# A change to a kernel

A Trainium2 kernel in raw Bass. Each change is traced through the code before it is run; then its result is given, and at the end why.

## The inputs

From the reference program:

~~~python
kernel_name = 'mk_adj_resnorm_d4_adj_r2_2a14a9'
~~~

The reference program's inputs, by name, type and shape:

~~~text
x: float32 [16, 512, 64]
adj: float32 [16, 512, 512]
nodemask: bool [16, 512]
L0_gnn_W1: float32 [64, 128]
L0_gnn_b1: float32 [128]
L0_gnn_W2: float32 [128, 64]
L0_gnn_b2: float32 [64]
L1_gnn_kernel: float32 [64, 64]
L2_gnn_gamma: float32 [64]
L2_gnn_beta: float32 [64]
L2_gnn_W: float32 [64, 64]
L2_gnn_b: float32 [64]
L3_gnn_W1: float32 [64, 64]
L3_gnn_b1: float32 [64]
L3_gnn_W2: float32 [64, 64]
L3_gnn_b2: float32 [64]
L3_gnn_W_ih: float32 [192, 64]
L3_gnn_b_ih: float32 [192]
L3_gnn_W_hh: float32 [192, 64]
L3_gnn_b_hh: float32 [192]
~~~

## The kernel

This version passes the check below. Parts that the changes do not touch are left out, as marked.

~~~python
from contextlib import ExitStack
import concourse.bass as bass
from concourse import mybir
ALU = mybir.AluOpType
ACT = mybir.ActivationFunctionType
DT = mybir.dt
F32, F16, BF16, U16, I16, I32, U8 = DT.float32, DT.float16, DT.bfloat16, DT.uint16, DT.int16, DT.int32, DT.uint8
B, N, C, H = 16, 512, 64, 128
P = 128
NT = N // P
PAIRS = B // 2
G = 16
# ... lines 13 to 18 left out
EPS = 1e-5
SLOTS = 4
# ... lines 21 to 34 left out
ROW_GROUP = (1, 1, 3, 3, 0, 0, 2, 2)
# ... lines 36 to 40 left out
def fields(t):
    at, views = 0, {}
# ... lines 43 to 71 left out
def hold(eng, sem, value, passed):
    eng.wait_ge(sem, value)
    eng.sem_inc(passed, 1)
def half(g, h):
    return [(q, g * SLOTS + q, g) for q in range(h * SLOTS // 2, (h + 1) * SLOTS // 2)]
# ... lines 77 to 89 left out
def build(nc, x_in, adj_in, mask_in, w0a, b0a, w0b, b0b, k1, gamma, beta, w2, b2,
          w3a, b3a, w3b, b3b, w_ih, b_ih, w_hh, b_hh, out):
    ctx = ExitStack()
    with ctx:
        def sb(name, shape, dt):
            return ctx.enter_context(nc.sbuf_tensor(name, shape, dt))
        def sem(name):
            return ctx.enter_context(nc.semaphore(name))
        parts_d = nc.dram_tensor("parts_d", [2, B, C, N], F16, kind="Internal").ap()
        adjt_d = nc.dram_tensor("adjt_d", [B, P, NT, N], BF16, kind="Internal").ap()
        xt_d = nc.dram_tensor("xt_d", [B, C, N], F32, kind="Internal").ap()
        consts_d = nc.dram_tensor("consts_d", [P, CONSTS], F32, kind="Internal").ap()
        x_all = sb("x_all", [P, NT, B, C], F32)
        ident = sb("ident", [P, P], F32)
# ... lines 104 to 108 left out
        stage_w = sb("stage_w", [P, 5, C], F32)
        ones_row = sb("ones_row", [1, P], F32)
# ... lines 111 to 114 left out
        b0b_s = sb("b0b_s", [1, C], F32)
        k1_s = sb("k1_s", [C, C], F32)
# ... lines 117 to 131 stand in the diff
            rows = [bank_ctx.enter_context(nc.psum_tensor(f"rows{i}", [P, 512], F32)) for i in range(2)]
            found_bank = bank_ctx.enter_context(nc.psum_tensor("found_bank", [P, 512], F32))
        ring = [ring_pair[:, i, :] for i in range(2)]
# ... lines 135 to 141 stand in the diff
                return sort_ctx.enter_context(nc.sbuf_tensor(name, shape, dt))
            keys = [ss(f"keys{n}", [P, PAIRS, N], F32) for n in range(2)]
            parts = ss("parts", [P, 3, PAIRS, N], F16)
            steps, size = [], 0
            for p, r, d in comparators(N):
                m = sum(1 for i in range(r, N, 2 * p) if i + p + d <= N)
                steps.append((p, r, d, m, size))
                size += PAIRS * m * p
            swapped = ss("swapped", [P, -(-size // 4) * 4], U8)
            swap = ss("swap", [P, 2, PAIRS * N // 2], F16)
# ... lines 152 to 158 left out
            stage = parts[:, :, :, :].rearrange("p s a n -> p (s a n)").bitcast(F32)
# ... lines 160 to 168 left out
        def sb(name, shape, dt):
            return first_ctx.enter_context(nc.sbuf_tensor(name, shape, dt))
# ... lines 171 to 227 left out
        first_ctx.close()
        sb = outer
# ... lines 230 to 252 stand in the diff
        last_dev = sb("last_dev", [P, B, NT], F32)
        names = """x_loaded w_loaded const cdone xT_ps xT_ev step_done stay_done swap_ready swap_used parts_ready
            parts_out rank_ready rankT_ps rankT_ev mask_ready mT_ps adj_loaded adjb_ready adjT_ps adjT_ev adj_out
            first_picked size_picked sums_ps sums_ev perm_made twos_done stage_ready stage_out consts_in neighT_ready nb_ps middle_ready apart_ready cnt_ps drop_ready rs_ps kept_made kept_ready nv_ps nv_read member_ready cw_ps cw_ev
# ... lines 257 to 263 stand in the diff
        fine_in = [sem(f"fine_in{n}") for n in range(4)]
        adjs_in = [sem(f"adjs_in{q}") for q in range(SLOTS)]
        block = ctx.enter_context(nc.Block())
        flat = "p a b -> p (a b)"
        nb, en, f1, f2, s1, s2 = (small[:, n, :] for n in range(6))
        def xb(b):
            return x_all[:, :, b, :]
# ... lines 271 to 275 left out
        def _(sp):
            for t in range(0, NT, 2):
# ... lines 278 to 292 stand in the diff
                    sp.dma_start(w0a_s[32 * q + 16 * h:32 * q + 16 * h + 16, :], w0a[at:at + 16, :]).then_inc(S["w_loaded"], 16)
            sp.wait_ge(S["stage_ready"], 1)
            sp.dma_start(consts_d, stage[:, 0:CONSTS]).then_inc(S["stage_out"], 16)
            sp.wait_ge(S["xT_ev"], PAIRS)
            for h in range(2):
                sp.dma_start(xt_d.rearrange("(a h) c n -> h c a n", h=2)[h], keys[0][C * h:C * h + C]).then_inc(S["xt_out"], 16)
            sp.wait_ge(S["span_ready"], 1)
            sp.wait_ge(S["unspan_clear"], 1)
            for h in range(2):
                for g8 in range(GROUPS):
                    for i in range(2):
                        to, at = sum_rows(g8) + 16 * i + 4 * (g8 % 4), C * h + 32 * i + 4 * g8
                        sp.dma_start(unspan[to:to + 4, :, h], span_of[at:at + 4, :]).then_inc(S["unspan_in"], 16)
            for s in range(2):
                sp.wait_ge(S["parts_ready"], s + 1)
                for h in range(2):
                    sp.dma_start(parts_d[s].rearrange("(a h) c n -> h c a n", h=2)[h], parts[C * h:C * h + C, s]).then_inc(S["parts_out"], 16)
            def load_adj(b):
                sp.dma_start(adj_f[:, :, :], adj_in[b].rearrange("(t p) n -> p t n", p=P)).then_inc(S["adj_loaded"], 16)
            sp.wait_ge(S["parts_out"], 64)
            load_adj(0)
            sp.dma_start(consts[:, :], consts_d).then_inc(S["consts_in"], 16)
            def fine_part(g8, n, s, lo, hi):
                slots_of = fine_rows[:, :, :].rearrange("p (q s e) n -> p q s e n", s=2, e=2)
                row, to = s * C + 8 * g8, 32 * ROW_GROUP[g8] + 8 * n
                return sp.dma_start(slots_of[to:to + 8, lo:hi, s, ROW_SLOT[g8], :], fine_t[row:row + 8, n, lo:hi, :])
            def place_fine(l):
                hold(sp, S["idxT_ev"], TURNS * l + 1, S["sp_passed"])
                if l == 0:
                    sp.wait_ge(S["cdone"], 4)
# ... lines 323 to 338 left out
            def store_adj(b):
                hold(sp, S["adjT_ev"], NT * b + NT, S["sp_passed"])
                sp.dma_start(adjt_d[b], neigh_t[:, :, :]).then_inc(S["adj_out"], 16)
            def body(b, l, d):
# ... lines 343 to 350 left out
                if d is not None:
# ... lines 352 to 354 left out
                    sp.dma_start(adj_l[:, :, :], adjt_d[d]).then_inc(S["adjl_in"], 16)
                    sp.dma_start(x_t[:, :], xt_d[d]).then_inc(S["x_t_in"], 16)
                if b is not None and b + 1 < B:
                    hold(sp, S["mask_used"], NT * b + NT, S["sp_passed"])
# ... lines 359 to 361 left out
            sp.wait_ge(S["cdone"], 3)
            for b in range(B):
                body(b, b - 1 if b else None, b - 2 if b > 1 else None)
# ... lines 365 to 376 stand in the diff
            sp.wait_ge(S["out_done"], 64)
        @block.gpsimd
        def _(g):
# ... lines 380 to 385 left out
            made(g.memset(ident[:, :], 0.0))
# ... lines 387 to 422 left out
        def _(pe):
            mm, tp = nc.tensor.matmul, nc.tensor.transpose
# ... lines 425 to 509 left out
            def spread(l, u):
                k, g8 = unit(u)
                at = P * (g8 % 4)
                to, behind = spread_bank(l, u)
# ... lines 514 to 519 left out
            def away(l, u):
# ... lines 521 to 532 left out
                mm(rows[u % 2][:, :], sel_f[r:r + 32, :], fine_rows[r:r + 32, 2 * k + ROW_SLOT[g8], :], start=True, stop=False,
                   tile_position=(r, 0), skip_group_check=True)
            def lookup(l, u):
# ... lines 536 to 539 left out
                for h in range(2):
                    for s in range(2):
                        ins = mm(rows[u % 2][C * h:C * h + C, :], table[:, s, GROUPS * h + g8, :], hot[:, u % HOT, h, :], start=False, stop=(s == 1),
                                 skip_group_check=True)
                ins.then_inc(S["row_ps"], 1)
            def total(l, m):
# ... lines 546 to 548 left out
                for u in range(4 * m, 4 * m + 4):
                    g8 = unit(u)[1]
                    to = sum_rows(g8)
                    mm(found_bank[to:to + 32, :], sum_to[:, g8 % 4, :], prod[:, u % DEEP, :], start=(m == 0), stop=(u >= UNITS - 4),
                       skip_group_check=True).then_inc(S["found_ps"], 1)
# ... lines 554 to 603 left out
            def sum_first(b, i):
# ... lines 605 to 607 left out
                for g in range(G - 1):
                    ins = mm(first_sum.rearrange("p (k c) -> p k c", k=TAUS), identb[:, :], plane[:, :, C * g:C * g + C], start=(g == 0), stop=(g == G - 2),
                             skip_group_check=True)
# ... lines 611 to 722 left out
                region(b, b + 1 if b + 1 < B else None, l, d)
            region(None, None, B - 1, B - 2)
# ... lines 725 to 795 stand in the diff
            for t in range(1, NT, 2):
                act.dma_start(x_all[:, t], x_in.rearrange("b (t p) c -> t p b c", p=P)[t]).then_inc(S["x_loaded"], 16)
# ... lines 798 to 804 stand in the diff
            act.wait_ge(S["cdone"], 1)
            for a in range(PAIRS):
                run(perm_2[:, a], place[:, :].rearrange("q (k t) -> q t k", t=2), ACT.Copy).then_inc(S["perm_made"], 1)
            stays = 0
            for n, (p, r, d, m, at) in enumerate(steps):
                if r:
                    act.wait_ge(S["step_done"], n)
                    wait(act, S["stay_done"], stays)
                    for src, dst in zip(staying(keys[n % 2], p, d), staying(keys[1 - n % 2], p, d)):
# ... lines 814 to 816 left out
            def convert_one(b, i):
                run(adj_b[:, i, :], adj_f[:, i, :], ACT.Copy, accum_out=rowsum[:, b, i:i + 1]).then_inc(S["adjb_ready"], 1)
# ... lines 819 to 823 left out
            def keep_one(b, j):
                act.wait_ge(S["adjT_ps"], NT * b + j + 1)
                run(neigh_t[:, j, :], ring[j % 2][:, :].bitcast(BF16)[:, 0:N], ACT.Copy).then_inc(S["adjT_ev"], 1)
# ... lines 827 to 831 left out
            def apart_from(b, i):
# ... lines 833 to 836 left out
                run(apart_of[:, i % 2, :], ring[i % 2][:, :], ACT.Abs, bias=s1[:, i:i + 1]).then_inc(S["apart_ready"], 1)
# ... lines 838 to 866 left out
            def chunk(b, i, n):
# ... lines 868 to 874 left out
                at = slice(512 * (n % 2), 512 * (n % 2) + 512)
                dst = cnt2[:, i % 2, at] if n < 2 else words[:, n // 2, at] if n < 6 else first[:, at]
# ... lines 877 to 944 left out
            def region(t, p, l, d):
# ... lines 946 to 999 left out
                if t is not None:
                    for u, k in enumerate(TURN_ORDER):
                        act.wait_ge(S["idxT_ps"], TURNS * t + u + 1)
                        if k < K:
                            run(idx_t[:, k, :], rows[u % 2][:, :].bitcast(F16)[:, 0:N], ACT.Copy).then_inc(S["idxT_ev"], 1)
                        else:
                            run(fine_t[:, 0, k - K, :], rows[u % 2][:, :].bitcast(BF16)[:, 0:N], ACT.Copy)
                            run(fine_t[:, 1, k - K, :], rows[u % 2][:, :].bitcast(BF16)[:, 0:N], ACT.Square).then_inc(S["idxT_ev"], 1)
# ... lines 1008 to 1019 left out
                region(b, b + 1 if b + 1 < B else None, l, d)
# ... lines 1021 to 1059 stand in the diff
        def _(dve):
            v = nc.vector
            tt, ts, stt = v.tensor_tensor, v.tensor_scalar, v.scalar_tensor_tensor
            count = [0]
            def did(ins):
                ins.then_inc(S["dve_chain"], 1)
                count[0] += 1
                return count[0]
            def need(n):
                if n > 0:
                    dve.wait_ge(S["dve_chain"], n)
            def then(ins):
                need(did(ins))
            def restart():
                need(count[0])
                dve.sem_clear(S["dve_chain"])
                count[0] = 0
            def tell(name):
                need(count[0])
                v.engine_nop().then_inc(S[name], 1)
# ... lines 1080 to 1455 left out
            def region(t_of, p, l, d):
# ... lines 1457 to 1524 left out
                restart()
# ... lines 1526 to 1528 left out
            for b in range(B):
                l, d = b - 1 if b else None, b - 2 if b > 1 else None
                for i in range(NT):
                    select(b, i, l)
# ... lines 1533 to 1633 stand in the diff
            then(v.reciprocal(last_dev[:, :, :], last_dev[:, :, :]))
            for i in range(NT):
                then(tt(x_all[:, i], x_all[:, i], last_mom[:, 0, :, i].unsqueeze(2).to_broadcast([P, B, C]), ALU.subtract))
                then(tt(x_all[:, i], x_all[:, i], last_dev[:, :, i].unsqueeze(2).to_broadcast([P, B, C]), ALU.mult))
                tell("tile_done")
# ... lines 1639 to 1655 left out
    for i, (shape, dtype) in enumerate(_OUTS):
# ... lines 1657 to 1661 left out
~~~

## The check

Each version is built for the chip and then run in the instruction-level simulator with its race detector on. The run must end, and the outputs must be finite and agree with the reference within bounds. A version can fail by a data race, a semaphore race, a deadlock, NaN or inf, wrong values, a read of memory that it has not written, or a refusal by the build. The simulator fills memory that was never written with NaN and refuses most reads of bytes that still belong to an earlier tile.

## Change 1, to the kernel above

~~~diff
--- before.py
+++ after.py
@@ -117,15 +117,16 @@
         rank_t = sb("rank_t", [P, NT, B, C], F16)
         span_of = sb("span_of", [P, 2, PAIRS], F32)
         unspan = sb("unspan", [P, 2, 2, PAIRS], F32)
-        gamma_s = sb("gamma_s", [C, 1], F32)
-        beta_s = sb("beta_s", [C, 1], F32)
-        w2_s = sb("w2_s", [C, C], F32)
-        b2_s = sb("b2_s", [C + 1, C], F32)
-        w3a_s = sb("w3a_s", [C, C], F32)
-        b3a_s = sb("b3a_s", [C, 1], F32)
-        w3b_s = sb("w3b_s", [C + 1, C], F32)
-        wih_s = sb("wih_s", [C + 1, 3 * C], F32)
-        whh_s = sb("whh_s", [C + 1, 3 * C], F32)
+        gamma_s = sb("gamma_s", [P, 1], F32)
+        beta_s = sb("beta_s", [P, 1], F32)
+        w2_s = sb("w2_s", [P, C], F32)
+        b2_s = sb("b2_s", [1, C], F32)
+        w3a_s = sb("w3a_s", [P, C], F32)
+        b3a_s = sb("b3a_s", [P, 1], F32)
+        w3b_s = sb("w3b_s", [P, C], F32)
+        b3b_s = sb("b3b_s", [1, C], F32)
+        bih_s = sb("bih_s", [1, 3 * C], F32)
+        bhh_s = sb("bhh_s", [1, 3 * C], F32)
         with ExitStack() as bank_ctx:
             ring_pair = bank_ctx.enter_context(nc.psum_tensor("ring", [P, 2, 512], F32))
             bcast = bank_ctx.enter_context(nc.psum_tensor("bcast", [P, 3, 512], F32))
@@ -135,7 +136,8 @@
         nb_sum = nv_sum = ring[1][:, 0:NT]
         dense_bank = bcast[:, 2, :]
         size_sum, first_sum = dense_bank[:, 0:TAUS * C], dense_bank[:, TAUS * C:2 * TAUS * C]
-        bank = [ctx.enter_context(nc.psum_tensor(f"bank{i}", [P, 2, 512], F32)) for i in range(SLOTS)]
+        bank = [ctx.enter_context(nc.psum_tensor(f"bank{i}", [P, 2, 512], F32)) for i in range(2)]
+        gates = ctx.enter_context(nc.psum_tensor("gates", [P, 4, 512], F32))
         sort_ctx = ExitStack()
         with sort_ctx:
             def ss(name, shape, dt):
@@ -230,23 +232,38 @@
         def slots(name, shape, dt):
             return [sb(f"{name}{i}", shape, dt) for i in range(SLOTS)]
         adj_s = slots("adj_s", [P, NT, N], BF16)
-        cur = slots("cur", [P, NT, C], F32)
-        cur_t = slots("cur_t", [C + 1, N], F32)
-        mid_t = slots("mid_t", [C + 1, N], F32)
-        msg_t = slots("msg_t", [C + 1, N], F32)
-        lin = slots("lin", [P, NT, C], F32)
-        scl = slots("scl", [P, NT, C], F32)
-        rest = slots("rest", [P, NT, C], F32)
-        cut = slots("cut", [P, 3, NT, C], BF16)
-        gate = slots("gate", [P, NT, 2 * C], F32)
-        cand = slots("cand", [P, NT, C], F32)
-        stat = slots("stat", [P, NT, 6], F32)
-        mom = slots("mom", [P, NT, 2], F32)
-        dev = slots("dev", [P, 2, NT], F32)
-        bn_stat = sb("bn_stat", [C, B, 6], F32)
-        bn_mom = sb("bn_mom", [C, 2], F32)
-        bn_s = sb("bn_s", [C, 4], F32)
-        w2f_s = sb("w2f_s", [C + 1, C], F32)
+        def two(name, shape, dt):
+            return [sb(f"{name}{i}", shape, dt) for i in range(2)]
+        cur = two("cur", [P, NT, 2 * C], F32)
+        cur_t = two("cur_t", [P, N], F32)
+        mid_t = two("mid_t", [P, N], F32)
+        msg_t = two("msg_t", [P, N], F32)
+        lin = two("lin", [P, NT, 2 * C], F32)
+        scl = two("scl", [P, NT, 2 * C], F32)
+        rest = two("rest", [P, NT, 2 * C], F32)
+        cut = two("cut", [P, 3, NT, 2 * C], BF16)
+        gate = two("gate", [P, NT, 2, 2 * C], F32)
+        cand = two("cand", [P, NT, 2 * C], F32)
+        stat = two("stat", [P, NT, 2, 6], F32)
+        mom = two("mom", [P, NT, 2, 2], F32)
+        dev = two("dev", [P, 2, NT, 2], F32)
+        bn_stat = sb("bn_stat", [P, PAIRS, 6], F32)
+        bn_mom = sb("bn_mom", [P, 2], F32)
+        bn_two = sb("bn_two", [P, 2], F32)
+        bn_s = sb("bn_s", [P, 4], F32)
+        stage_two = sb("stage_two", [P, 4, 2, C], F32)
+        mean_of = sb("mean_of", [P, P], F32)
+        shift_of = sb("shift_of", [P, P], F32)
+        w2_two = sb("w2_two", [P, 2 * C], F32)
+        w2f_s = sb("w2f_s", [P, 2 * C], F32)
+        w3a_two = sb("w3a_two", [P, 2 * C], F32)
+        w3b_two = sb("w3b_two", [P, 2 * C], F32)
+        wih_s = sb("wih_s", [P, 3 * C], F32)
+        whh_s = sb("whh_s", [P, 3 * C], F32)
+        b2_two = sb("b2_two", [1, 2 * C], F32)
+        b3b_two = sb("b3b_two", [1, 2 * C], F32)
+        b_gates = sb("b_gates", [1, 4 * C], F32)
+        b2f_s = sb("b2f_s", [P, 2 * C], F32)
         root = sb("root", [P, B, NT], F32)
         inv_root = sb("inv_root", [P, B, NT], F32)
         last_mom = sb("last_mom", [P, 2, B, NT], F32)
@@ -257,7 +274,7 @@
             tile_read cnt_read mask_used idx_ready idxT_ps idxT_ev table_in adjl_in bc_ps place_ps
             odd_in later_in hot_ready row_ps prod_by_act prod_by_dve found_ps nb_read sum_ev xt_out span_ready unspan_clear unspan_in x_t_in x1T_ps x1T_ev gcn_ev h_ps h_ev y_ps z_ready
             sd_ready x1_ready tr_ps split_ready g_ps dve_chain out_done sp_passed pe_passed w23_ready wT_ps
-            l1_done bT_ps bn_read bn_var bn_dev bn_shift b2f_ps w2f_ready roots2 cur_ready xt_ps xt_ev lin_ps
+            l1_done bT_ps bn_read bn_var bn_dev bn_shift b2f_ps w2f_ready bn_half bn_ps m2_ev roots2 cur_ready xt_ps xt_ev lin_ps
             cut_ready agg_ps var_ready dev_ready x3_ready ht_ps ht_ev m1_ps m1_ev m2_ps cut2_ready msg_ps msg_ev
             gate_ps rz_ready cand_ready new_ready graph_done last_var last_dev_ready tile_done""".split()
         S = {n: sem(n) for n in names}
@@ -278,15 +295,17 @@
                 sp.dma_start(x_all[:, t], x_in.rearrange("b (t p) c -> t p b c", p=P)[t]).then_inc(S["x_loaded"], 16)
             for dst, src in ((w0a_x[:, :], w0a), (b0a_s[:, :], b0a.rearrange("(h o) -> h o", o=1)), (w0b_s[:, :], w0b),
                              (b0b_s[:, :], b0b.rearrange("(o c) -> o c", o=1)), (k1_s[:, :], k1), (mask_u[:, :], mask_in),
-                             (gamma_s[:, :], gamma.rearrange("(c o) -> c o", o=1)), (beta_s[:, :], beta.rearrange("(c o) -> c o", o=1)),
-                             (w2_s[:, :], w2), (b2_s[C:C + 1, :], b2.rearrange("(o c) -> o c", o=1)), (w3a_s[:, :], w3a),
-                             (b3a_s[:, :], b3a.rearrange("(c o) -> c o", o=1)), (w3b_s[0:C, :], w3b),
-                             (w3b_s[C:C + 1, :], b3b.rearrange("(o c) -> o c", o=1)),
+                             (b2_s[:, :], b2.rearrange("(o c) -> o c", o=1)), (b3b_s[:, :], b3b.rearrange("(o c) -> o c", o=1)),
                              (stage_w[0:96, 0:2, :], w_ih.rearrange("(s p) c -> p s c", p=96)),
                              (stage_w[0:96, 2:4, :], w_hh.rearrange("(s p) c -> p s c", p=96)),
-                             (wih_s[C:C + 1, :], b_ih.rearrange("(o c) -> o c", o=1)),
-                             (whh_s[C:C + 1, :], b_hh.rearrange("(o c) -> o c", o=1))):
+                             (bih_s[:, :], b_ih.rearrange("(o c) -> o c", o=1)),
+                             (bhh_s[:, :], b_hh.rearrange("(o c) -> o c", o=1))):
                 sp.dma_start(dst, src).then_inc(S["w_loaded"], 16)
+            for g in range(2):
+                at = slice(C * g, C * g + C)
+                for dst, src in ((gamma_s, gamma.rearrange("(c o) -> c o", o=1)), (beta_s, beta.rearrange("(c o) -> c o", o=1)),
+                                 (b3a_s, b3a.rearrange("(c o) -> c o", o=1)), (w2_s, w2), (w3a_s, w3a), (w3b_s, w3b)):
+                    sp.dma_start(dst[at, :], src).then_inc(S["w_loaded"], 16)
             for q in range(4):
                 for h in range(2):
                     at = 32 * h + 16 * (q % 2)
@@ -365,12 +384,12 @@
             body(None, B - 1, B - 2)
             body(None, None, B - 1)
             sp.wait_ge(S["l1_done"], 1)
-            with sp.Fori(0, B // SLOTS) as g0:
-                b0 = g0 * SLOTS
-                for q in range(SLOTS):
-                    b = b0 + q
-                    hold(sp, S["graph_done"], b + 1, S["sp_passed"])
-                    sp.dma_start(adj_s[q][:, :, :], adjt_d[b]).then_inc(adjs_in[q], 16)
+            for a in range(PAIRS):
+                if a >= 2:
+                    sp.wait_ge(S["msg_ps"], a - 1)
+                for g in range(2):
+                    q = 2 * (a % 2) + g
+                    sp.dma_start(adj_s[q][:, :, :], adjt_d[2 * a + g]).then_inc(adjs_in[q], 16)
             for t in range(NT):
                 sp.wait_ge(S["tile_done"], t + 1)
                 sp.dma_start(out.rearrange("b (t p) c -> t p b c", p=P)[t], x_all[:, t]).then_inc(S["out_done"], 16)
@@ -725,71 +744,93 @@
             region(None, None, None, B - 1)
             pe.wait_ge(S["l1_done"], 1)
             for s in range(4):
-                ins = tp(bank[0][0:C, 0, 96 * s:96 * s + 96], stage_w[0:96, s, :], ident[0:96, 0:96])
+                ins = tp(bank[0][:, 0, 96 * s:96 * s + 96], stage_two[0:96, s, :, :].rearrange("p g c -> p (g c)"), ident[0:96, 0:96])
             ins.then_inc(S["wT_ps"], 1)
             pe.wait_ge(S["w23_ready"], 2)
-            for b in range(B):
-                if b >= 2:
-                    pe.wait_ge(S["bn_read"], b - 1)
+            def both(t, a, i):
+                return t[:, i, 2 * a:2 * a + 2, :].rearrange("p g c -> p (g c)")
+            for a in range(PAIRS):
+                if a >= 2:
+                    pe.wait_ge(S["bn_read"], a - 1)
                 for i in range(NT):
-                    ins = tp(bank[b % 2][0:C, 0, P * i:P * i + P], x_all[:, i, b, :], ident[:, :])
+                    ins = tp(bank[a % 2][:, 0, P * i:P * i + P], both(x_all, a, i), ident[:, :])
                 ins.then_inc(S["bT_ps"], 1)
+            pe.wait_ge(S["bn_half"], 1)
+            mm(gates[:, 0, 0:2], mean_of[:, :], bn_two[:, :], start=True, stop=True).then_inc(S["bn_ps"], 1)
             pe.wait_ge(S["bn_shift"], 1)
-            mm(bank[2][C:C + 1, 0, 0:C], bn_s[:, 3:4], w2_s[:, :], start=True, stop=True).then_inc(S["b2f_ps"], 1)
+            mm(gates[:, 1, 0:2 * C], shift_of[:, :], w2_two[:, :], start=True, stop=False)
+            mm(gates[:, 1, 0:2 * C], ones_row[:, :], b2_two[:, :], start=False, stop=True).then_inc(S["b2f_ps"], 1)
             pe.wait_ge(S["w2f_ready"], 1)
-            def turn(q, k, src):
-                for i in range(NT):
-                    ins = tp(bank[q][0:C, k, P * i:P * i + P], src[:, i, :], ident[:, :])
-                return ins
             def stage(new, old):
-                for q, b, g in old:
-                    hold(pe, S["x3_ready"], b + 1, S["pe_passed"])
-                    turn(q, 1, cur[q]).then_inc(S["ht_ps"], 1)
-                for q, b, g in old:
-                    hold(pe, S["ht_ev"], b + 1, S["pe_passed"])
-                    mm(bank[q][0:C, 0, :], w3a_s[:, :], cur_t[q][0:C, :], start=True, stop=True).then_inc(S["m1_ps"], 1)
-                for q, b, g in old:
-                    pe.wait_ge(S["m1_ev"], b + 1)
+                if old is not None:
+                    a, w = old, old % 2
+                    pe.wait_ge(S["x3_ready"], a + 1)
                     for i in range(NT):
-                        ins = mm(bank[q][:, 1, C * i:C * i + C], mid_t[q][:, P * i:P * i + P], w3b_s[:, :], start=True, stop=True)
+                        ins = tp(bank[1][:, 0, P * i:P * i + P], cur[w][:, i, :], ident[:, :])
+                    ins.then_inc(S["ht_ps"], 1)
+                    pe.wait_ge(S["ht_ev"], a + 1)
+                    mm(bank[1][:, 1, :], w3a_two[:, :], cur_t[w][:, :], start=True, stop=True).then_inc(S["m1_ps"], 1)
+                    pe.wait_ge(S["m1_ev"], a + 1)
+                    for i in range(NT):
+                        mm(bank[1][:, 0, P * i:P * i + P], mid_t[w][:, P * i:P * i + P], w3b_two[:, :], start=True, stop=False)
+                        ins = mm(bank[1][:, 0, P * i:P * i + P], ones_row[:, :], b3b_two[:, :], start=False, stop=True)
                     ins.then_inc(S["m2_ps"], 1)
-                for q, b, g in new:
-                    hold(pe, S["cur_ready"], b + 1, S["pe_passed"])
-                    turn(q, 0, cur[q]).then_inc(S["xt_ps"], 1)
-                for q, b, g in new:
-                    pe.wait_ge(S["xt_ev"], b + 1)
+                if new is not None:
+                    a, w = new, new % 2
                     for i in range(NT):
-                        ins = mm(bank[q][:, 1, C * i:C * i + C], cur_t[q][:, P * i:P * i + P], w2f_s[:, :], start=True, stop=True)
+                        ins = tp(bank[0][:, 0, P * i:P * i + P], both(x_all, a, i), ident[:, :])
+                    ins.then_inc(S["xt_ps"], 1)
+                    pe.wait_ge(S["xt_ev"], a + 1)
+                    for i in range(NT):
+                        ins = mm(bank[0][:, 1, P * i:P * i + P], cur_t[w][:, P * i:P * i + P], w2f_s[:, :], start=True, stop=True)
                     ins.then_inc(S["lin_ps"], 1)
-                for q, b, g in old:
-                    pe.wait_ge(S["cut2_ready"], b + 1)
+                if old is not None:
+                    a, w = old, old % 2
+                    pe.wait_ge(S["cut2_ready"], a + 1)
                     for j in range(NT):
                         for s in range(3):
-                            ins = mm(bank[q][0:C, 0, :], cut[q][:, s, j, :], adj_s[q][:, j, :], start=(j == 0 and s == 0), stop=(j == NT - 1 and s == 2))
+                            for g in range(2):
+                                ins = mm(bank[1][C * g:C * g + C, 1, :], cut[w][:, s, j, C * g:C * g + C], adj_s[2 * w + g][:, j, :],
+                                         start=(j == 0 and s == 0), stop=(j == NT - 1 and s == 2), skip_group_check=True)
                     ins.then_inc(S["msg_ps"], 1)
-                for q, b, g in new:
-                    pe.wait_ge(adjs_in[q], 16 * (g + 1))
-                    pe.wait_ge(S["cut_ready"], b + 1)
+                if new is not None:
+                    a, w = new, new % 2
+                    for g in range(2):
+                        pe.wait_ge(adjs_in[2 * w + g], 16 * (a // 2 + 1))
+                    pe.wait_ge(S["cut_ready"], a + 1)
+                    for g in range(2):
+                        for i in range(NT):
+                            to = P * i + C * g
+                            for j in range(NT):
+                                for s in range(3):
+                                    ins = mm(bank[0][:, 0, to:to + C], adj_s[2 * w + g][:, j, P * i:P * i + P], cut[w][:, s, j, C * g:C * g + C],
+                                             start=(j == 0 and s == 0), stop=(j == NT - 1 and s == 2))
+                    ins.then_inc(S["agg_ps"], 1)
+                if old is not None:
+                    a, w = old, old % 2
+                    pe.wait_ge(S["msg_ev"], a + 1)
+                    if a:
+                        pe.wait_ge(S["cand_ready"], a)
                     for i in range(NT):
-                        for j in range(NT):
-                            for s in range(3):
-                                ins = mm(bank[q][:, 0, C * i:C * i + C], adj_s[q][:, j, P * i:P * i + P], cut[q][:, s, j, :],
-                                         start=(j == 0 and s == 0), stop=(j == NT - 1 and s == 2))
-                    ins.then_inc(S["agg_ps"], 1)
-                for q, b, g in old:
-                    pe.wait_ge(S["msg_ev"], b + 1)
-                    for i in range(NT):
-                        dst = bank[q][:, i // 2, 256 * (i % 2):256 * (i % 2) + 256]
-                        mm(dst[:, 0:3 * C], msg_t[q][:, P * i:P * i + P], wih_s[:, :], start=True, stop=False, skip_group_check=True)
-                        mm(dst[:, 0:2 * C], cur_t[q][:, P * i:P * i + P], whh_s[:, 0:2 * C], start=False, stop=True, skip_group_check=True)
-                        ins = mm(dst[:, 3 * C:4 * C], cur_t[q][:, P * i:P * i + P], whh_s[:, 2 * C:3 * C], start=True, stop=True, skip_group_check=True)
+                        of = slice(P * i, P * i + P)
+                        dst = [gates[:, 2 * g + i // 2, 256 * (i % 2):256 * (i % 2) + 256] for g in range(2)]
+                        for g in range(2):
+                            mm(dst[g], ones_row[:, :], b_gates[:, :], start=True, stop=False, skip_group_check=True)
+                        for g in range(2):
+                            r = slice(C * g, C * g + C)
+                            mm(dst[g][:, 0:3 * C], msg_t[w][r, of], wih_s[r, :], start=False, stop=False, skip_group_check=True, tile_position=(C * g, 0))
+                        for g in range(2):
+                            r = slice(C * g, C * g + C)
+                            mm(dst[g][:, 0:2 * C], cur_t[w][r, of], whh_s[r, 0:2 * C], start=False, stop=True, skip_group_check=True, tile_position=(C * g, 0))
+                        for g in range(2):
+                            r = slice(C * g, C * g + C)
+                            ins = mm(dst[g][:, 3 * C:4 * C], cur_t[w][r, of], whh_s[r, 2 * C:3 * C], start=False, stop=True, skip_group_check=True,
+                                     tile_position=(C * g, 0))
                     ins.then_inc(S["gate_ps"], 1)
-            stage(half(0, 0), [])
-            stage(half(0, 1), half(0, 0))
-            with pe.Fori(1, B // SLOTS) as g0:
-                stage(half(g0, 0), half(g0 - 1, 1))
-                stage(half(g0, 1), half(g0, 0))
-            stage([], half(B // SLOTS - 1, 1))
+            stage(0, None)
+            for a in range(1, PAIRS):
+                stage(a, a - 1)
+            stage(None, PAIRS - 1)
         @block.scalar
         def _(act):
             run = nc.scalar.activation
@@ -798,7 +839,7 @@
             for a in range(PAIRS):
                 act.wait_ge(S["xT_ps"], a + 1)
                 run(keys[0][:, a, :], ring[a % 2][:, :], ACT.Copy).then_inc(S["xT_ev"], 1)
-            act.wait_ge(S["w_loaded"], 16 * 26)
+            act.wait_ge(S["w_loaded"], 16 * (12 + 12 + 8))
             run(mask_f[:, :], mask_u[:, :], ACT.Copy).then_inc(S["mask_ready"], 1)
             act.wait_ge(S["mT_ps"], 1)
             run(mask_t[:, :, :].rearrange(flat), bcast[:, 0, 0:NT * B], ACT.Copy).then_inc(S["mask_ready"], 1)
@@ -1021,39 +1062,43 @@
             region(None, None, B - 1, B - 2)
             region(None, None, None, B - 1)
             act.wait_ge(S["wT_ps"], 1)
-            run(wih_s[0:C, :], bank[0][0:C, 0, 0:3 * C], ACT.Copy).then_inc(S["w23_ready"], 1)
-            run(whh_s[0:C, :], bank[0][0:C, 0, 3 * C:6 * C], ACT.Copy).then_inc(S["w23_ready"], 1)
+            run(wih_s[:, :], bank[0][:, 0, 0:3 * C], ACT.Copy).then_inc(S["w23_ready"], 1)
+            run(whh_s[:, :], bank[0][:, 0, 3 * C:6 * C], ACT.Copy).then_inc(S["w23_ready"], 1)
             run(root[:, :, :], rowsum[:, :, :], ACT.Sqrt).then_inc(S["roots2"], 1)
             act.wait_ge(S["bn_var"], 1)
             run(bn_s[:, 1:2], bn_s[:, 0:1], ACT.Sqrt).then_inc(S["bn_dev"], 1)
             def stage(new, old):
-                for q, b, g in old:
-                    act.wait_ge(S["ht_ps"], b + 1)
-                    run(cur_t[q][0:C, :], bank[q][0:C, 1, :], ACT.Copy).then_inc(S["ht_ev"], 1)
-                for q, b, g in old:
-                    act.wait_ge(S["m1_ps"], b + 1)
-                    run(mid_t[q][0:C, :], bank[q][0:C, 0, :], ACT.Relu, bias=b3a_s[:, :]).then_inc(S["m1_ev"], 1)
-                for q, b, g in new:
-                    act.wait_ge(S["xt_ps"], b + 1)
-                    run(cur_t[q][0:C, :], bank[q][0:C, 0, :], ACT.Copy).then_inc(S["xt_ev"], 1)
-                for q, b, g in old:
-                    act.wait_ge(S["msg_ps"], b + 1)
-                    run(msg_t[q][0:C, :], bank[q][0:C, 0, :], ACT.Relu).then_inc(S["msg_ev"], 1)
-                for q, b, g in new:
-                    act.wait_ge(S["var_ready"], b + 1)
-                    run(dev[q][:, 1, :], dev[q][:, 0, :], ACT.Sqrt).then_inc(S["dev_ready"], 1)
-                for q, b, g in old:
-                    act.wait_ge(S["gate_ps"], b + 1)
-                    run(gate[q][:, :, :], bank[q][:, :, :].rearrange("p k (i n) -> p (k i) n", i=2)[:, :, 0:2 * C], ACT.Sigmoid).then_inc(S["rz_ready"], 1)
-                for q, b, g in old:
-                    act.wait_ge(S["cand_ready"], b + 1)
-                    run(cand[q][:, :, :], scl[q][:, :, :], ACT.Tanh).then_inc(S["new_ready"], 1)
-            stage(half(0, 0), [])
-            stage(half(0, 1), half(0, 0))
-            with act.Fori(1, B // SLOTS) as g0:
-                stage(half(g0, 0), half(g0 - 1, 1))
-                stage(half(g0, 1), half(g0, 0))
-            stage([], half(B // SLOTS - 1, 1))
+                if old is not None:
+                    a, w = old, old % 2
+                    act.wait_ge(S["ht_ps"], a + 1)
+                    run(cur_t[w][:, :], bank[1][:, 0, :], ACT.Copy).then_inc(S["ht_ev"], 1)
+                    act.wait_ge(S["m1_ps"], a + 1)
+                    run(mid_t[w][:, :], bank[1][:, 1, :], ACT.Relu, bias=b3a_s[:, :]).then_inc(S["m1_ev"], 1)
+                    act.wait_ge(S["m2_ps"], a + 1)
+                    run(scl[w][:, :, :].rearrange(flat), bank[1][:, 0, :], ACT.Relu).then_inc(S["m2_ev"], 1)
+                if new is not None:
+                    a, w = new, new % 2
+                    act.wait_ge(S["xt_ps"], a + 1)
+                    run(cur_t[w][:, :], bank[0][:, 0, :], ACT.Copy).then_inc(S["xt_ev"], 1)
+                if old is not None:
+                    a, w = old, old % 2
+                    act.wait_ge(S["msg_ps"], a + 1)
+                    run(msg_t[w][:, :], bank[1][:, 1, :], ACT.Relu).then_inc(S["msg_ev"], 1)
+                if new is not None:
+                    a, w = new, new % 2
+                    act.wait_ge(S["var_ready"], a + 1)
+                    run(dev[w][:, 1], dev[w][:, 0], ACT.Sqrt).then_inc(S["dev_ready"], 1)
+                if old is not None:
+                    a, w = old, old % 2
+                    act.wait_ge(S["gate_ps"], a + 1)
+                    for g in range(2):
+                        run(gate[w][:, :, g, :], gates[:, 2 * g:2 * g + 2, :].rearrange("p k (i n) -> p (k i) n", i=2)[:, :, 0:2 * C], ACT.Sigmoid).then_inc(S["rz_ready"], 1)
+                    act.wait_ge(S["cand_ready"], a + 1)
+                    run(cand[w][:, :, :].rearrange(flat), scl[w][:, :, :].rearrange(flat), ACT.Tanh).then_inc(S["new_ready"], 1)
+            stage(0, None)
+            for a in range(1, PAIRS):
+                stage(a, a - 1)
+            stage(None, PAIRS - 1)
             act.wait_ge(S["last_var"], 1)
             run(last_dev[:, :, :], last_mom[:, 1], ACT.Sqrt).then_inc(S["last_dev_ready"], 1)
         @block.vector
@@ -1533,101 +1578,130 @@
                 region(b, b + 1 if b + 1 < B else None, l, d)
             region(None, None, B - 1, B - 2)
             region(None, None, None, B - 1)
-            for q in range(SLOTS):
-                for t in (cur_t, mid_t, msg_t):
-                    did(v.memset(t[q][C:C + 1, :], 1.0))
+            def twice(t):
+                return t.unsqueeze(2).to_broadcast([P, NT, 2, C])
+            did(v.tensor_copy(stage_two[0:96], stage_w[0:96, 0:4, :].unsqueeze(2).to_broadcast([96, 4, 2, C])))
+            for g in range(2):
+                did(tt(mean_of[:, C * g:C * g + C], ident[:, 0:C], ident[:, C:2 * C], ALU.add))
+            need(count[0])
+            then(ts(mean_of[:, :], mean_of[:, :], 0.5, None, ALU.mult))
             tell("l1_done")
-            for b in range(B):
-                dve.wait_ge(S["bT_ps"], b + 1)
-                v.bn_stats(bn_stat[:, b, :], bank[b % 2][0:C, 0, :]).then_inc(S["bn_read"], 1)
-            dve.wait_ge(S["bn_read"], B)
+            for big_w in (w2_two, w3a_two, w3b_two):
+                did(v.memset(big_w[:, :], 0.0))
+            need(count[0])
+            for big_w, one_w in ((w2_two, w2_s), (w3a_two, w3a_s), (w3b_two, w3b_s)):
+                for g in range(2):
+                    did(v.tensor_copy(big_w[C * g:C * g + C, C * g:C * g + C], one_w[C * g:C * g + C, :]))
+            for g in range(2):
+                did(v.tensor_copy(b2_two[:, C * g:C * g + C], b2_s[:, :]))
+                did(v.tensor_copy(b3b_two[:, C * g:C * g + C], b3b_s[:, :]))
+            did(tt(b_gates[:, 0:2 * C], bih_s[:, 0:2 * C], bhh_s[:, 0:2 * C], ALU.add))
+            did(v.tensor_copy(b_gates[:, 2 * C:3 * C], bih_s[:, 2 * C:3 * C]))
+            did(v.tensor_copy(b_gates[:, 3 * C:4 * C], bhh_s[:, 2 * C:3 * C]))
+            for a in range(PAIRS):
+                dve.wait_ge(S["bT_ps"], a + 1)
+                v.bn_stats(bn_stat[:, a, :], bank[a % 2][:, 0, :]).then_inc(S["bn_read"], 1)
+            dve.wait_ge(S["bn_read"], PAIRS)
             then(v.bn_aggr(bn_mom[:, :], bn_stat[:, :, :].rearrange(flat)))
-            then(ts(bn_s[:, 0:1], bn_mom[:, 1:2], EPS, None, ALU.add))
+            did(v.tensor_copy(bn_two[:, 0:1], bn_mom[:, 0:1]))
+            then(tt(bn_two[:, 1:2], bn_mom[:, 0:1], bn_mom[:, 0:1], ALU.mult))
+            then(tt(bn_two[:, 1:2], bn_two[:, 1:2], bn_mom[:, 1:2], ALU.add))
+            tell("bn_half")
+            dve.wait_ge(S["bn_ps"], 1)
+            then(v.tensor_copy(bn_mom[:, :], gates[:, 0, 0:2]))
+            then(tt(bn_s[:, 0:1], bn_mom[:, 0:1], bn_mom[:, 0:1], ALU.mult))
+            then(tt(bn_s[:, 0:1], bn_mom[:, 1:2], bn_s[:, 0:1], ALU.subtract))
+            then(ts(bn_s[:, 0:1], bn_s[:, 0:1], EPS, None, ALU.add))
             tell("bn_var")
             dve.wait_ge(S["bn_dev"], 1)
             then(v.reciprocal(bn_s[:, 1:2], bn_s[:, 1:2]))
             then(tt(bn_s[:, 2:3], bn_s[:, 1:2], gamma_s[:, :], ALU.mult))
             then(tt(bn_s[:, 3:4], bn_s[:, 2:3], bn_mom[:, 0:1], ALU.mult))
             then(tt(bn_s[:, 3:4], beta_s[:, :], bn_s[:, 3:4], ALU.subtract))
+            then(v.tensor_copy(shift_of[:, :], bn_s[:, 3:4].to_broadcast([P, P])))
             tell("bn_shift")
-            did(ts(w2f_s[0:C, :], w2_s[:, :], bn_s[:, 2:3], None, ALU.mult))
-            dve.wait_ge(S["b2f_ps"], 1)
-            did(tt(w2f_s[C:C + 1, :], bank[2][C:C + 1, 0, 0:C], b2_s[C:C + 1, :], ALU.add))
+            did(ts(w2f_s[:, :], w2_two[:, :], bn_s[:, 2:3], None, ALU.mult))
             dve.wait_ge(S["roots2"], 1)
             did(v.reciprocal(inv_root[:, :, :], root[:, :, :]))
+            dve.wait_ge(S["b2f_ps"], 1)
+            did(v.tensor_copy(b2f_s[:, :], gates[:, 1, 0:2 * C]))
             tell("w2f_ready")
-            dve.wait_ge(S["w23_ready"], 2)
-            v.engine_nop().then_inc(S["graph_done"], SLOTS)
             restart()
-            def cut3(q, name):
-                then(v.tensor_copy(cut[q][:, 0], scl[q][:, :, :]))
-                then(tt(rest[q][:, :, :], scl[q][:, :, :], cut[q][:, 0], ALU.subtract))
-                then(v.tensor_copy(cut[q][:, 1], rest[q][:, :, :]))
-                tt(cut[q][:, 2], rest[q][:, :, :], cut[q][:, 1], ALU.subtract).then_inc(S[name], 1)
-            def moments_of(q, src):
+            def cut3(w, name):
+                then(v.tensor_copy(cut[w][:, 0], scl[w][:, :, :]))
+                then(tt(rest[w][:, :, :], scl[w][:, :, :], cut[w][:, 0], ALU.subtract))
+                then(v.tensor_copy(cut[w][:, 1], rest[w][:, :, :]))
+                tt(cut[w][:, 2], rest[w][:, :, :], cut[w][:, 1], ALU.subtract).then_inc(S[name], 1)
+            def moments_of(w, part):
                 for i in range(NT):
-                    did(v.bn_stats(stat[q][:, i, :], src[:, i, :]))
+                    for g in range(2):
+                        did(v.bn_stats(stat[w][:, i, g, :], part(i, g)))
                 need(count[0])
                 for i in range(NT):
-                    did(v.bn_aggr(mom[q][:, i, :], stat[q][:, i, :]))
+                    for g in range(2):
+                        did(v.bn_aggr(mom[w][:, i, g, :], stat[w][:, i, g, :]))
                 need(count[0])
-            def spread_of(t):
-                return t.unsqueeze(2).to_broadcast([P, NT, C])
-            def per_tile(bank_half):
-                return bank_half[:, 0:NT * C].rearrange("p (t c) -> p t c", t=NT)
+            def wide(t):
+                return t.rearrange("p t (g c) -> p t g c", g=2)
+            def per_graph(t, a):
+                return t[:, 2 * a:2 * a + 2, :].rearrange("p g t -> p t g").unsqueeze(3).to_broadcast([P, NT, 2, C])
+            def of_bank(t):
+                return t.rearrange("p (t n) -> p t n", t=NT)
+            def x_of(a):
+                return x_all[:, :, 2 * a:2 * a + 2, :].rearrange("p t g c -> p t (g c)")
             def stage(new, old, done):
-                for q, b, g in new:
-                    v.tensor_copy(cur[q][:, :, :], x_all[:, :, b, :]).then_inc(S["cur_ready"], 1)
-                for q, b, g in old:
-                    dve.wait_ge(S["m2_ps"], b + 1)
-                    then(ts(scl[q][:, :, :], per_tile(bank[q][:, 1]), 0.0, None, ALU.max))
-                    cut3(q, "cut2_ready")
-                for q, b, g in new:
-                    dve.wait_ge(S["lin_ps"], b + 1)
-                    did(v.tensor_copy(lin[q][:, :, :], per_tile(bank[q][:, 1])))
-                    then(tt(scl[q][:, :, :], per_tile(bank[q][:, 1]), spread_of(inv_root[:, b, :]), ALU.mult))
-                    cut3(q, "cut_ready")
-                for q, b, g in done:
-                    moments_of(q, x_all[:, :, b, :])
-                    did(v.tensor_copy(last_mom[:, 0, b, :], mom[q][:, :, 0]))
-                    did(ts(last_mom[:, 1, b, :], mom[q][:, :, 1], EPS, None, ALU.add))
-                for q, b, g in new:
-                    dve.wait_ge(S["agg_ps"], b + 1)
-                    dve.wait_ge(S["cut_ready"], b + 1)
-                    then(tt(rest[q][:, :, :], per_tile(bank[q][:, 0]), spread_of(root[:, b, :]), ALU.mult))
-                    then(tt(lin[q][:, :, :], lin[q][:, :, :], rest[q][:, :, :], ALU.subtract))
-                    then(stt(out=lin[q][:, :, :], in0=lin[q][:, :, :], scalar=0.01, in1=lin[q][:, :, :], op0=ALU.mult, op1=ALU.max))
-                    then(tt(cur[q][:, :, :], cur[q][:, :, :], lin[q][:, :, :], ALU.add))
-                    moments_of(q, cur[q])
-                    ts(dev[q][:, 0, :], mom[q][:, :, 1], EPS, None, ALU.add).then_inc(S["var_ready"], 1)
-                for q, b, g in new:
-                    then(tt(cur[q][:, :, :], cur[q][:, :, :], spread_of(mom[q][:, :, 0]), ALU.subtract))
-                for q, b, g in new:
-                    dve.wait_ge(S["dev_ready"], b + 1)
-                    then(v.reciprocal(dev[q][:, 1, :], dev[q][:, 1, :]))
-                    tt(cur[q][:, :, :], cur[q][:, :, :], spread_of(dev[q][:, 1, :]), ALU.mult).then_inc(S["x3_ready"], 1)
-                for q, b, g in old:
-                    dve.wait_ge(S["rz_ready"], b + 1)
-                    dve.wait_ge(S["cut2_ready"], b + 1)
-                    pieces = bank[q][:, :, :].rearrange("p k (i n) -> p (k i) n", i=2)
-                    then(tt(scl[q][:, :, :], pieces[:, :, 3 * C:4 * C], gate[q][:, :, 0:C], ALU.mult))
-                    tt(scl[q][:, :, :], pieces[:, :, 2 * C:3 * C], scl[q][:, :, :], ALU.add).then_inc(S["cand_ready"], 1)
-                for q, b, g in old:
-                    dve.wait_ge(S["new_ready"], b + 1)
-                    then(tt(rest[q][:, :, :], cur[q][:, :, :], cand[q][:, :, :], ALU.subtract))
-                    then(tt(rest[q][:, :, :], rest[q][:, :, :], gate[q][:, :, C:2 * C], ALU.mult))
-                    then(tt(cand[q][:, :, :], cand[q][:, :, :], rest[q][:, :, :], ALU.add))
-                    did(tt(x_all[:, :, b, :], cur[q][:, :, :], cand[q][:, :, :], ALU.add))
-                    tell("graph_done")
-            stage(half(0, 0), [], [])
-            stage(half(0, 1), half(0, 0), [])
-            restart()
-            with dve.Fori(1, B // SLOTS) as g0:
-                stage(half(g0, 0), half(g0 - 1, 1), half(g0 - 1, 0))
-                stage(half(g0, 1), half(g0, 0), half(g0 - 1, 1))
-                restart()
-            stage([], half(B // SLOTS - 1, 1), half(B // SLOTS - 1, 0))
-            stage([], [], half(B // SLOTS - 1, 1))
+                if old is not None:
+                    a, w = old, old % 2
+                    dve.wait_ge(S["m2_ev"], a + 1)
+                    cut3(w, "cut2_ready")
+                if new is not None:
+                    a, w = new, new % 2
+                    dve.wait_ge(S["lin_ps"], a + 1)
+                    then(tt(lin[w][:, :, :], of_bank(bank[0][:, 1, :]), b2f_s[:, :].unsqueeze(1).to_broadcast([P, NT, 2 * C]), ALU.add))
+                    then(tt(wide(scl[w][:, :, :]), wide(lin[w][:, :, :]), per_graph(inv_root, a), ALU.mult))
+                    cut3(w, "cut_ready")
+                if done is not None:
+                    a, w = done, done % 2
+                    moments_of(w, lambda i, g: x_all[:, i, 2 * a + g, :])
+                    did(v.tensor_copy(last_mom[:, 0, 2 * a:2 * a + 2, :].rearrange("p g t -> p t g"), mom[w][:, :, :, 0]))
+                    then(ts(last_mom[:, 1, 2 * a:2 * a + 2, :].rearrange("p g t -> p t g"), mom[w][:, :, :, 1], EPS, None, ALU.add))
+                if new is not None:
+                    a, w = new, new % 2
+                    dve.wait_ge(S["agg_ps"], a + 1)
+                    dve.wait_ge(S["cut_ready"], a + 1)
+                    then(tt(wide(rest[w][:, :, :]), wide(of_bank(bank[0][:, 0, :])), per_graph(root, a), ALU.mult))
+                    then(tt(lin[w][:, :, :], lin[w][:, :, :], rest[w][:, :, :], ALU.subtract))
+                    then(stt(out=lin[w][:, :, :], in0=lin[w][:, :, :], scalar=0.01, in1=lin[w][:, :, :], op0=ALU.mult, op1=ALU.max))
+                    then(tt(cur[w][:, :, :], x_of(a), lin[w][:, :, :], ALU.add))
+                    moments_of(w, lambda i, g: cur[w][:, i, C * g:C * g + C])
+                    ts(dev[w][:, 0], mom[w][:, :, :, 1], EPS, None, ALU.add).then_inc(S["var_ready"], 1)
+                    then(tt(wide(cur[w][:, :, :]), wide(cur[w][:, :, :]), mom[w][:, :, :, 0].unsqueeze(3).to_broadcast([P, NT, 2, C]), ALU.subtract))
+                    dve.wait_ge(S["dev_ready"], a + 1)
+                    then(v.reciprocal(dev[w][:, 1], dev[w][:, 1]))
+                    tt(wide(cur[w][:, :, :]), wide(cur[w][:, :, :]), dev[w][:, 1].unsqueeze(3).to_broadcast([P, NT, 2, C]), ALU.mult).then_inc(S["x3_ready"], 1)
+                if old is not None:
+                    a, w = old, old % 2
+                    dve.wait_ge(S["rz_ready"], 2 * a + 2)
+                    dve.wait_ge(S["cut2_ready"], a + 1)
+                    pieces = gates[:, :, :].rearrange("p (g k) (i n) -> p g (k i) n", g=2, i=2)
+                    for g in range(2):
+                        did(tt(scl[w][:, :, C * g:C * g + C], pieces[:, g, :, 3 * C:4 * C], gate[w][:, :, g, 0:C], ALU.mult))
+                    need(count[0])
+                    for g in range(2):
+                        did(tt(scl[w][:, :, C * g:C * g + C], pieces[:, g, :, 2 * C:3 * C], scl[w][:, :, C * g:C * g + C], ALU.add))
+                    tell("cand_ready")
+                    dve.wait_ge(S["new_ready"], a + 1)
+                    dve.wait_ge(S["x3_ready"], a + 1)
+                    then(tt(rest[w][:, :, :], cur[w][:, :, :], cand[w][:, :, :], ALU.subtract))
+                    then(tt(wide(rest[w][:, :, :]), wide(rest[w][:, :, :]), gate[w][:, :, :, C:2 * C], ALU.mult))
+                    then(tt(cand[w][:, :, :], cand[w][:, :, :], rest[w][:, :, :], ALU.add))
+                    then(tt(x_of(a), cur[w][:, :, :], cand[w][:, :, :], ALU.add))
+            stage(0, None, None)
+            stage(1, 0, None)
+            for a in range(2, PAIRS):
+                stage(a, a - 1, a - 2)
+            stage(None, PAIRS - 1, PAIRS - 2)
+            stage(None, None, PAIRS - 1)
             restart()
             v.engine_nop().then_inc(S["last_var"], 1)
             dve.wait_ge(S["last_dev_ready"], 1)
~~~

### Trace

1. Inventory of the diff.
   - Weight tiles: `gamma_s`..`w3b_s` grow to P rows; `b3b_s`, `bih_s`, `bhh_s` are new; `wih_s`/`whh_s` move to the late region.
   - PSUM: `bank` becomes 2 x [P,2,512], `gates` [P,4,512] is new.
   - Late SBUF: pair-wide `cur`..`dev`, block-diagonal weights, `stage_two`, `mean_of`, `shift_of`, bias rows.
   - Semaphores: `bn_half`, `bn_ps`, `m2_ev` added; `cur_ready` and `graph_done` no longer used.
   - SP: weight loads changed, adjacency loads unrolled by pair.
   - PE: pair transposes, batch-norm matmuls, new `stage`.
   - ACT: `w_loaded` count, full-width copies, `scl` relu, two sigmoids.
   - DVE: setup, batch-norm merge, new `stage`.

2. Do the weight counts agree? The tuple holds 6 + 2 + 2 + 2 = 12 DMAs, the g loop 2 x 6 = 12, and `w0a_s` 4 x 2 = 8. That is 32, and ACT waits `16 * (12 + 12 + 8)`. The old count was 18 + 8 = 26. Other `w_loaded` waits, if any, are in lines left out.

3. Space. PSUM: `bank` takes 2 x 2 banks and `gates` 4, so 8 of 8; the earlier 2+3+2+1 banks are in `bank_ctx`, which closes first. SBUF per partition: `cur_t`, `mid_t`, `msg_t` shrink from 24576 to 12288 bytes. The late additions are about 10 KiB: `stage_two` 2048, `wih_s`+`whh_s` 1536, `b_gates` 1024, and ten or so tiles of 512. The early part grows by about 256 bytes. The late region does not grow.

4. Setup before `l1_done`. `stage_two[0:96]` copies `stage_w` with a repeated g dimension, so `tp` of [96,128] gives [128,96], and four of them fill 384 columns = 6C. `mean_of` is `ident[:,0:C] + ident[:,C:2C]`, halved: entry (p,m) is 0.5 where p and m agree modulo 64. `need(count[0])` separates the adds from the scaling, and `tell("l1_done")` waits for all. Could another engine still read an aliased early buffer when DVE writes `stage_two`? DVE has run `region(None, None, None, B - 1)`; its waits are left out, so this cannot be settled here. The replaced memsets also wrote late tiles at this point, but only row C.

5. Batch norm. `w2_two`, `w3a_two`, `w3b_two` are zeroed, `need(count[0])`, then the diagonal blocks are copied partition for partition. PE at a=2 waits `bn_read` >= 1, the reader of bank[0]; at a=7 it waits 6. `bn_two` holds mean and mean squared + var, each step closed by `then`. The averaging matmul follows `bn_half`, and E minus mean squared gives the joint variance over equal halves of 4096 values. `shift_of.T @ w2_two` puts shift @ w2 in every row for both column blocks, then `ones_row` x `b2_two` accumulates with `start=False`. `w2f_s` scales rows of the block diagonal. `b2f_s` is copied after `b2f_ps`, and `tell("w2f_ready")` covers it.

6. Adjacency slots. Pair a uses slots 2(a%2)+g. At a=2, SP waits `msg_ps` >= 1: pair 0's msg matmuls, which follow its agg matmuls on PE, are done. At a=7 it waits 6, pair 5. PE waits `16 * (a // 2 + 1)`: 16, 16, 32, ..., 64. Only one load per slot semaphore is in flight, so no partial completions mix.

7. Bank[0]. `xt` of pair 1 overwrites half 0, which DVE read for `rest` of pair 0; PE has passed `x3_ready` >= 1, issued after that read was awaited. Half 1 is rewritten by `lin` after PE passed the earlier `cut_ready`, whose chain follows the `lin` read. Agg writes half 0 after `xt_ev`. Each agg group closes before the next start, so the bank-wide bit clearing is harmless.

8. Bank[1]. `ht` for pair 1 overwrites half 0, read by ACT into `scl` for pair 0. DVE waited `m2_ev` before `cut2_ready`, which PE waited, so this is ordered. `m1` rewrites half 1 after `msg_ev`. `m2` rewrites half 0 after `ht_ev`. Msg interleaves g=0 on partitions 0-63 with g=1 on 64-127: a `first_mm` clears only the quadrants it writes, as the Trainium skill's PSUM page says, so neither start destroys the other's partial.

9. Gates. Does a row-tile pair share a bank? For i=0 the destinations are banks 0 and 2, for i=3 banks 1 and 3; g=0 and g=1 at tiles (0,0) and (64,0) always target different banks. The K=1 bias matmul into `dst[1]` and the (64,0) matmul into it have the (0,0) matmul, which reuses the bias's rows, between them. The skill warns of different row tiles in one bank at once, so some risk remains here. Bias covers all 256 columns with `start=True`, and the rest accumulates; column block 3C:4C gets b_hh plus h·W, block 2C:3C gets b_ih plus msg·W. The start for i=1 clears bits of i=0's half only after that sum is finished. Reuse: `cand_ready` >= a follows the awaited DVE reads, and those follow both sigmoids through `rz_ready` >= 2a+2 (2, 4, ..., 16). For a=0 the readers were the `bn_mom` and `b2f_s` copies, closed by `w2f_ready`.

10. SBUF reuse with w = a%2. ACT writes `scl[w]` for old after `m2_ps`, downstream of `x3_ready`, after DVE's cut. DVE writes `scl[w]` for a new pair after it waited `new_ready` of pair a-2, the Tanh. `cut[w]` is rewritten in old after `agg_ps`, in new after the a-2 gates, which follow msg on PE. `cur[w]` is rewritten after `m2_ev` of a-2, past the `ht` transposes. `cur_t[w]` is overwritten by ACT after `ht_ps`, issued behind `lin`. `dev[w][:,0]` is rewritten after the earlier `dev_ready`.

11. DVE's unchained writes. The last `cut3` subtraction is awaited by `cut_ready` or `cut2_ready` before `rest` is rewritten. The `x3_ready` multiply is awaited by `dve.wait_ge(S["x3_ready"], a + 1)` before `cur` is read. The `done` moments read `x_all` after its `then`. Removing `cur_ready` leaves PE reading `x_all` directly: its layer-one writes precede `l1_done`, and the layer-three write comes after `lin_ps` of that pair.

12. Cycle check for stage 1. PE ht needs DVE's `x3_ready` of the stage before; m1 and m2 need only ACT. DVE cuts old; `xt` and `lin` free its new cut; msg then agg follow. ACT takes msg before `var_ready`, DVE takes agg before that, then gates, sigmoid, cand, tanh. No wait points backwards. The last stages (None,7,6) and (None,None,7) contain only satisfied values. `dve_chain` reaches about 450, under the 512 that `w_loaded` reaches.

13. Operands. Broadcasts such as `per_graph` have partitions plus three free dims. Every tensor_tensor with a PSUM input has the other in SBUF. Bias rows sit at partition 0 on both sides. The GRU form cand + z(h - cand), plus `cur`, is kept.

14. Weighing: no printed line yields a certain fault. The riskiest new accesses are the early writes to `stage_two`/`mean_of` in reused memory, whose ordering waits are left out, and the row-tiled gate sums, closed by `2 * g + i // 2` giving separate banks and by the wait on `cand_ready`. The forecast is a pass.

Verdict before the run: it passes the check (chance of passing: 80 in 100).

### Result

The version passed the check. It also gave the right result on a Trainium2 chip.

## Why change 1 passed

A near version failed with a data race:

~~~text
RaceCondition: Single-core race (core 0)
READ(mean_of) without proper synchronization with prior op WRITE(mean_of) which is DVE instruction #4880, but this READ is only synchronized with DVE instructions through #4878.
Prior Instruction I-36559 : DVE TensorTensor out=[dt.float32@mean_of_set:[[128, 128], [1, 64]]] in=[dt.float32@ident_set:[[128, 128], [1, 64]], dt.float32@ident_set+64:[[128, 128], [1, 64]]] op=AluOpType.add  update:S[dve_chain]++1
[cut]
~~~

From that version to this one:

~~~diff
--- before.py
+++ after.py
@@ -1584,4 +1584,5 @@
             for g in range(2):
                 did(tt(mean_of[:, C * g:C * g + C], ident[:, 0:C], ident[:, C:2 * C], ALU.add))
+            need(count[0])
             then(ts(mean_of[:, :], mean_of[:, :], 0.5, None, ALU.mult))
             tell("l1_done")
~~~

The place that the near version broke is the setup of `mean_of`. Two `did(tt(mean_of[:, C * g:C * g + C], ...))` adds write its halves, and `then(ts(mean_of[:, :], mean_of[:, :], 0.5, None, ALU.mult))` reads both. `did` only increments `dve_chain`, and `then` waits after its own instruction, so it does not guard the read. The added `need(count[0])` waits on `dve_chain` for both adds before the multiply.

The near version lacks that one line. Its message names the write as #4880, with output `mean_of` at offset 0, so the g=0 add, while the read is synchronized only through #4878. The part of the message that is shown does not print the reader. The code leaves only the `ts`, the instruction directly behind the missing line: every later reader of `mean_of` stands behind the wait inside `then`, which covers both adds.

The rule comes from the message and from the Trainium skill's VectorE page: the drain between Vector instructions does not make a same-engine read-after-write safe, and a semaphore does. Downstream, `then` and `tell("l1_done")` finish the multiply, and PE's averaging matmul also waits `bn_half`. This version passed in the simulator and on the chip; the near version on a chip is not run.

The trace in hindsight. Step 4 decided it: "`need(count[0])` separates the adds from the scaling".

Step 1 is false for one tile in "`gamma_s`..`w3b_s` grow to P rows": `b2_s`, which stands in that range, shrinks from C + 1 rows to one.

Step 5 is false in "each step closed by `then`": the copy into `bn_two[:, 0:1]` is a `did`, covered by the `need` inside the next `then`.

Step 14 calls the gate sums "closed by `2 * g + i // 2`", but that separates g=0 from g=1 and i=0, 1 from i=2, 3, not i=0 from i=1 or i=2 from i=3. Within banks 2 and 3, the bias matmul of i=1 or i=3 follows the (64,0) matmul of the i before, with only a bias matmul into another bank between. The chip's right result shows no harm there, without proving an order.

Step 4's doubt about aliased early buffers rested on left-out waits; the pass settles it for the simulator.

To carry over. When a change adds Vector instructions that build a tile in pieces and then update it in place, check that a wait on the pieces' increments stands before the update; a helper that waits after its own instruction does not protect that instruction's read.
